# Splitting the first-layernorm transpose evacuation between ScalarE and VectorE by tile parity

A Trainium2 kernel in raw Bass for eight cores, reviewed for correctness before it was run.

## The reference

~~~python
import numpy as np
import jax
import jax.numpy as jnp
def _softmax(x, axis=-1):
    return jax.nn.softmax(x, axis=axis)
def _gelu(x):
    return jax.nn.gelu(x, approximate=True)
def _silu(x):
    return jax.nn.silu(x)
def _sigmoid(x):
    return jax.nn.sigmoid(x)
def _layernorm(x, axis=-1, eps=1e-5):
    m = jnp.mean(x, axis=axis, keepdims=True)
    v = jnp.var(x, axis=axis, keepdims=True)
    return (x - m) / jnp.sqrt(v + eps)
def _scatter_add(tgt, idx, src, axis=0):
    return tgt.at[idx].add(src)
def _segment_sum(src, seg, n):
    return jax.ops.segment_sum(src, seg, n)
kernel_name = 'mk_sandwich_d1_jaxref_1024_98165c'
def setup_inputs(seed: int = 0):
    np.random.seed(seed)
    _w = jnp.asarray
    def _L0_attn_setup():
        import jax, jax.numpy as jnp
        import numpy as np
        DIM = 1024
        STATE_DIM = 256
        SEL_HIDDEN = 512
        BATCH = 4
        SEQ = 4096
        key = jax.random.key(seed)
        ks = jax.random.split(key, 6)
        x = jax.random.normal(ks[0], (BATCH, SEQ, DIM), dtype=jnp.float32)
        W_in = jax.random.normal(ks[1], (STATE_DIM, DIM), dtype=jnp.float32) / np.sqrt(DIM)
        W_sel_in = jax.random.normal(ks[2], (SEL_HIDDEN, DIM), dtype=jnp.float32) / np.sqrt(DIM)
        W_sel_out = jax.random.normal(ks[3], (4 * STATE_DIM, SEL_HIDDEN), dtype=jnp.float32) / np.sqrt(SEL_HIDDEN)
        W_out = jax.random.normal(ks[4], (DIM, STATE_DIM), dtype=jnp.float32) / np.sqrt(STATE_DIM)
        d_param = jnp.ones((STATE_DIM,), dtype=jnp.float32)
        return {'x': x, 'W_in': W_in, 'W_sel_in': W_sel_in, 'W_sel_out': W_sel_out, 'W_out': W_out, 'd_param': d_param}
    _L0_attn_in = _L0_attn_setup()
    def _L0_ffn_setup():
        import jax, jax.numpy as jnp
        import numpy as np
        B, S, D_MODEL, D_HIDDEN = (4, 2048, 1024, 4096)
        def act_quant(x):
            scale = 127.0 / jnp.clip(jnp.max(jnp.abs(x), axis=-1, keepdims=True), 1e-05)
            return jnp.clip(jnp.round(x * scale), -128, 127) / scale
        def weight_quant(w):
            scale = 1.0 / jnp.clip(jnp.mean(jnp.abs(w)), 1e-05)
            return jnp.clip(jnp.round(w * scale), -1, 1) / scale
        def bit_linear(x, w):
            xq = x + jax.lax.stop_gradient(act_quant(x) - x)
            wq = w + jax.lax.stop_gradient(weight_quant(w) - w)
            return jnp.einsum('bsd,hd->bsh', xq, wq)
        def depthwise_conv1d(x_bcl, w, b):
            y = jax.lax.conv_general_dilated(x_bcl, w, window_strides=(1,), padding=[(1, 1)], dimension_numbers=('NCH', 'OIH', 'NCH'), feature_group_count=x_bcl.shape[1])
            return y + b[None, :, None]
        key = jax.random.key(seed)
        ks = jax.random.split(key, 5)
        lim1 = 1.0 / np.sqrt(D_MODEL)
        lim2 = 1.0 / np.sqrt(D_HIDDEN)
        limc = 1.0 / np.sqrt(3.0)
        return {'x': jax.random.normal(ks[0], (B, S, D_MODEL), dtype=jnp.float32), 'w1': jax.random.uniform(ks[1], (D_HIDDEN, D_MODEL), jnp.float32, -lim1, lim1), 'conv_w': jax.random.uniform(ks[2], (D_HIDDEN, 1, 3), jnp.float32, -limc, limc), 'conv_b': jax.random.uniform(ks[3], (D_HIDDEN,), jnp.float32, -limc, limc), 'w2': jax.random.uniform(ks[4], (D_MODEL, D_HIDDEN), jnp.float32, -lim2, lim2)}
    _L0_ffn_in = _L0_ffn_setup()
    _d = {
        "L0_attn_x": _L0_attn_in["x"],
        "L0_attn_W_in": _L0_attn_in["W_in"],
        "L0_attn_W_sel_in": _L0_attn_in["W_sel_in"],
        "L0_attn_W_sel_out": _L0_attn_in["W_sel_out"],
        "L0_attn_W_out": _L0_attn_in["W_out"],
        "L0_attn_d_param": _L0_attn_in["d_param"],
        "L0_ffn_w1": _L0_ffn_in["w1"],
        "L0_ffn_conv_w": _L0_ffn_in["conv_w"],
        "L0_ffn_conv_b": _L0_ffn_in["conv_b"],
        "L0_ffn_w2": _L0_ffn_in["w2"],
    }
    _x0 = _d["L0_attn_x"]
    _d["L0_attn_x"] = jax.random.normal(jax.random.fold_in(jax.random.key(seed), 1), (8, 4096, 1024), dtype=_x0.dtype)
    del _x0
    return _d
def reference(L0_attn_x, L0_attn_W_in, L0_attn_W_sel_in, L0_attn_W_sel_out, L0_attn_W_out, L0_attn_d_param, L0_ffn_w1, L0_ffn_conv_w, L0_ffn_conv_b, L0_ffn_w2):
    def _L0_attn_ref(x, W_in, W_sel_in, W_sel_out, W_out, d_param):
        import jax, jax.numpy as jnp
        import numpy as np
        DIM = 1024
        STATE_DIM = 256
        SEL_HIDDEN = 512
        BATCH = 4
        SEQ = 4096
        u = jnp.einsum('btd,nd->btn', x, W_in)
        sel_h = jax.nn.silu(jnp.einsum('btd,hd->bth', x, W_sel_in))
        gates = jnp.einsum('bth,gh->btg', sel_h, W_sel_out)
        a_raw, b_raw, c_raw, d_raw = jnp.split(gates, 4, axis=-1)
        a = jax.nn.sigmoid(a_raw)
        b = jnp.tanh(b_raw)
        c = jnp.tanh(c_raw)
        dg = jax.nn.sigmoid(d_raw)
        bu = b * u
        aT = jnp.swapaxes(a, 0, 1)
        buT = jnp.swapaxes(bu, 0, 1)
        h0 = jnp.zeros((x.shape[0], W_in.shape[0]), dtype=x.dtype)
        def step(h_prev, ab):
            a_t, bu_t = ab
            h_t = a_t * h_prev + bu_t
            return (h_t, h_t)
        _, hT = jax.lax.scan(step, h0, (aT, buT))
        h = jnp.swapaxes(hT, 0, 1)
        y = c * h + d_param[None, None, :] * dg * u
        return jnp.einsum('btn,dn->btd', y, W_out)
    def _L0_ffn_ref(x, w1, conv_w, conv_b, w2):
        import jax, jax.numpy as jnp
        import numpy as np
        B, S, D_MODEL, D_HIDDEN = (4, 2048, 1024, 4096)
        def act_quant(x):
            scale = 127.0 / jnp.clip(jnp.max(jnp.abs(x), axis=-1, keepdims=True), 1e-05)
            return jnp.clip(jnp.round(x * scale), -128, 127) / scale
        def weight_quant(w):
            scale = 1.0 / jnp.clip(jnp.mean(jnp.abs(w)), 1e-05)
            return jnp.clip(jnp.round(w * scale), -1, 1) / scale
        def bit_linear(x, w):
            xq = x + jax.lax.stop_gradient(act_quant(x) - x)
            wq = w + jax.lax.stop_gradient(weight_quant(w) - w)
            return jnp.einsum('bsd,hd->bsh', xq, wq)
        def depthwise_conv1d(x_bcl, w, b):
            y = jax.lax.conv_general_dilated(x_bcl, w, window_strides=(1,), padding=[(1, 1)], dimension_numbers=('NCH', 'OIH', 'NCH'), feature_group_count=x_bcl.shape[1])
            return y + b[None, :, None]
        h = bit_linear(x, w1)
        h = depthwise_conv1d(h.transpose(0, 2, 1), conv_w, conv_b)
        h = h.transpose(0, 2, 1)
        h = jax.nn.silu(h)
        return bit_linear(h, w2)
    x = L0_attn_x
    x = x + _layernorm(_L0_attn_ref(_layernorm(x, axis=-1), L0_attn_W_in, L0_attn_W_sel_in, L0_attn_W_sel_out, L0_attn_W_out, L0_attn_d_param), axis=-1)
    x = x + _layernorm(_L0_ffn_ref(_layernorm(x, axis=-1), L0_ffn_w1, L0_ffn_conv_w, L0_ffn_conv_b, L0_ffn_w2), axis=-1)
    return x
~~~

## The kernel before

This version passed the check below.

Parts that the change does not touch are left out, as marked.

~~~python
import numpy as np
import concourse.bass as bass
import concourse.mybir as mybir
from collections import deque
from contextlib import ExitStack
from concourse.bass_utils import run_bass_kernel_spmd
from concourse.alu_op_type import AluOpType as OP
F32 = mybir.dt.float32
BF16 = mybir.dt.bfloat16
F8 = mybir.dt.float8e4
AF = mybir.ActivationFunctionType
AX = mybir.AxisListType.X
D = 1024
T_TOK = 4096
HD = 4096
NST = 256
SEL = 512
EPS = 1e-5
RC = 12582912.0
NG = 32
NB = 16
NF = 8
NXS = 11
NH4 = 72
DP = 2048
NP = 16
LAG = 6
class Q:
    OWN = {"v": "dv", "a": "ac", "t": "pe", "g": "gp"}
# ... lines 30 to 33 left out
    def fresh(self, en, toks):
        need = {}
        for t in toks:
            if t is not None and t[1] > max(self.met[en].get(t[0], 0), need.get(t[0], 0)):
                need[t[0]] = t[1]
        self.met[en].update(need)
        return list(need.items())
    def wait(self, en, *toks):
        for s, v in self.fresh(en, toks):
            self.q[en].append(lambda e, S, s=s, v=v: e.wait_ge(S[s], v))
# ... lines 44 to 59 left out
    def dma(self, en, out, in_, sem, *toks, turn=False):
        self.wait(en, *toks, (sem, self.cnt.get(sem, 0)))
        self.cnt[sem] = self.cnt.get(sem, 0) + 16
        kind = {"transpose": True} if turn else {}
# ... lines 64 to 67 left out
def build_program():
    nc = bass.Bass("TRN2", target_bir_lowering=False)
    x_h = nc.dram_tensor("x", [T_TOK, D], F32, kind="ExternalInput").ap()
    winT_h = nc.dram_tensor("winT", [128, 8 * NST], F32, kind="ExternalInput").ap()
    wselT_h = nc.dram_tensor("wselT", [128, 8 * SEL], F32, kind="ExternalInput").ap()
    wsoT_h = nc.dram_tensor("wsoT", [128, 4 * D], F32, kind="ExternalInput").ap()
    woutT_h = nc.dram_tensor("woutT", [128, 2 * D], F32, kind="ExternalInput").ap()
    w1T_h = nc.dram_tensor("w1T", [128, 8 * HD], F32, kind="ExternalInput").ap()
    w2T_h = nc.dram_tensor("w2T", [128, 32 * D], F32, kind="ExternalInput").ap()
    dp_h = nc.dram_tensor("dp", [128, 2], F32, kind="ExternalInput").ap()
    cw_h = nc.dram_tensor("cw", [128, 96], F32, kind="ExternalInput").ap()
    cb_h = nc.dram_tensor("cb", [128, 32], F32, kind="ExternalInput").ap()
    out_h = nc.dram_tensor("out", [T_TOK, D], F32, kind="ExternalOutput").ap()
    x2_h = nc.dram_tensor("x2c", [T_TOK, D], F32, kind="Internal").ap()
# ... lines 82 to 157 left out
    ps = lambda name, cols: st_.enter_context(nc.psum_tensor(name, [128, cols], F32))
    with st_:
# ... lines 160 to 162 left out
        pT1 = ps("pT1", 512)
        pT0b = pT0.ap().bitcast(BF16).rearrange("p (k t) -> p k t", k=8)
        pT1b = pT1.ap().bitcast(BF16).rearrange("p (k t) -> p k t", k=8)
        hp3 = hp.ap().rearrange("p (b t) -> p b t", b=8)
        hs4 = hs.ap().rearrange("p (f c t) -> p f c t", f=2, c=32)
        held3 = held.ap().rearrange("p (c t) -> p c t", c=32)
        h43 = h4.ap().rearrange("p (c t) -> p c t", c=NH4)
        rcc = consts[:, 0:1]
        nrc = consts[:, 3:4]
        one1 = ones[:, 0:1]
        none1 = consts[:, 2:3]
        nhalf = consts[:, 1:2]
        col = {}
        def sc(name, k=0, n=1):
            if (name, k) not in col:
                col[(name, k)] = len(col)
                assert len(col) <= 256
            c = col[(name, k)]
            return sm[:, c:c + n]
        V = lambda f, *t, **kw_: q.op("v", f, *t, **kw_)
        A = lambda f, *t, **kw_: q.op("a", f, *t, **kw_)
        G = lambda f, *t, **kw_: q.op("g", f, *t, **kw_)
        P = lambda f, *t, **kw_: q.op("t", f, *t, **kw_)
        G(lambda e: e.memset(consts[:, 0:1], RC))
        G(lambda e: e.memset(consts[:, 1:2], -0.5))
        G(lambda e: e.memset(consts[:, 2:3], -1.0))
        g_nrc = G(lambda e: e.memset(consts[:, 3:4], -RC))
        t = G(lambda e: e.memset(ones[:, :], 1.0))
        g_idf = G(lambda e: e.affine_select(
            identf[:, :], ones[:, :], [[1, 128]], OP.is_equal, 0.0,
            base=0, channel_multiplier=-1), t)
        q.wait("g", g_idf)
        v_idb = V(lambda e: e.tensor_copy(identb[:, :], identf[:, :]), g_idf)
        d_win = q.dma("g", winT[:, :], winT_h[:, :], "wa0")
        d_wsel = q.dma("g", wselT[:, :], wselT_h[:, :], "wa1")
        d_wso = q.dma("g", wsoT[:, :], wsoT_h[:, :], "wa2")
        Z = lambda n=NG + 2: [None] * n
        x_ld, v_st1, g_nm, g_r1, g_c, a_xn, p_t1, v_t1 = (Z(), Z(), Z(), Z(), Z(), Z(), Z(),
                                                                Z())
        p_u, p_sel, a_u, a_selh, p_bc, p_ad, a_bc, a_ad = (Z(), Z(), Z(), Z(), Z(), Z(), Z(), Z())
        v_bu, v_du, v_ch, v_y = Z(), Z(), Z(), Z()
        p_o, v_st2, g_r2, v_x2, d_x2 = Z(), Z(), Z(), Z(), Z()
        v_mx, a_sq, g_r3, v_a1, a_k, v_xq, p_t2, a_t2 = Z(), Z(), Z(), Z(), Z(), Z(), Z(), Z()
        pT0_free, pT1_free = [None], [None]
        a_junk = [None]
        n_ld = [0]
        def slot(gi):
            return xs[(gi + 6) % NXS]
        def load_x_to(gi):
            while n_ld[0] <= max(gi, min(gi + 2, NXS - 1)):
                load_x(n_ld[0])
                n_ld[0] += 1
        def load_x(gi):
            if gi >= NG:
                return
            old = gi - NXS
            x_ld[gi] = q.dma("sy", slot(gi)[:, 0:D], x_h[128 * gi:128 * (gi + 1), :],
                             "xl%d" % (gi % NXS),
                             *((g_c[old], d_x2[old]) if old >= 0 else ()))
        def cols(name, k, n):
            for j in range(n):
                sc(name, n * k + j)
            at = col[(name, n * k)]
            return sm[:, at:at + n]
        def ln1_stats(gi):
            X, k = slot(gi), gi % 2
            both = cols("bn1", k, 12)
            old = v_st1[gi - 2] if gi >= 2 else None
            V(lambda e: e.bn_stats(both[:, 0:6], X[:, 0:512]), x_ld[gi], old)
            t = V(lambda e: e.bn_stats(both[:, 6:12], X[:, 512:1024]))
            v_st1[gi] = V(lambda e: e.bn_aggr(X[:, D:D + 2], both), t)
        def ln1_chain(gi):
            X, k, nm = slot(gi), gi % 2, nmean[:, gi:gi + 1]
            r1, ee, nb = sc("r1", k), sc("e1", k), sc("nb1", k)
            t = G(lambda e: e.tensor_scalar(ee, X[:, D + 1:D + 2], EPS, None, OP.add), v_st1[gi])
            g_nm[gi] = G(lambda e: e.tensor_scalar(nm, X[:, D:D + 1], -1.0, None, OP.mult))
            t = G(lambda e: e.tensor_tensor(r1, ee, nhalf, OP.pow), t)
            g_r1[gi] = G(lambda e: e.tensor_scalar(nb, nm, r1, None, OP.mult), t, g_nm[gi])
        def ln1_xn(gi):
            a_xn[gi] = A(lambda e: e.activation(
                xn[gi % 2][:, :], slot(gi)[:, 0:D], AF.Identity, bias=sc("nb1", gi % 2),
                scale=sc("r1", gi % 2)), p_t1[gi - 2] if gi >= 2 else None, g_r1[gi])
        def ln1_T(gi):
            q.wait("t", v_idb, a_xn[gi], pT0_free[0])
            for k in range(8):
                p_t1[gi] = P(lambda e, k=k: e.transpose(
                    pT0b[:, k, :], xn[gi % 2][:, 128 * k:128 * (k + 1)], identb[:, :]),
                    inc=(k == 7))
        def ln1_Tev(gi):
            b, s = gi // 2, gi % 2
            dst = xinT[b % 2].ap().rearrange("p (k t) -> p k t", k=8)[:, :, 128 * s:128 * (s + 1)]
            pT0_free[0] = v_t1[gi] = V(lambda e: e.tensor_copy(dst, pT0b[:, :, :]),
                         p_sel[b - 2] if b >= 2 else None, p_t1[gi])
        def usel_mm(b):
            xT = xinT[b % 2]
            q.wait("t", v_t1[2 * b + 1], d_win, pT1_free[0])
            for n in range(2):
                for k in range(8):
                    p_u[b] = P(lambda e, n=n, k=k: e.matmul(
                        pT1[:, 256 * n:256 * (n + 1)],
                        winT[:, 256 * k + 128 * n:256 * k + 128 * (n + 1)],
                        xT[:, 256 * k:256 * (k + 1)], start=(k == 0), stop=(k == 7)),
                        inc=(n == 1 and k == 7))
            q.wait("t", d_wsel, a_bc[b - 1] if b else None)
            for m in range(4):
                for k in range(8):
                    p_sel[b] = P(lambda e, m=m, k=k: e.matmul(
                        pF[:, 256 * m:256 * (m + 1)],
                        wselT[:, 512 * k + 128 * m:512 * k + 128 * (m + 1)],
                        xT[:, 256 * k:256 * (k + 1)], start=(k == 0), stop=(k == 7)),
                        inc=(m == 3 and k == 7))
        def u_ev(b):
            pT1_free[0] = a_u[b] = A(lambda e: e.activation(u_sb[b % 2][:, :], pT1[:, :], AF.Identity),
                                     v_du[b - 2] if b >= 2 else None, p_u[b])
        def selh_ev(b):
            a_selh[b] = A(lambda e: e.activation(selh[:, :], pF[:, 0:1024], AF.Silu),
                          p_ad[b - 1] if b else None, p_sel[b])
        def gates_mm(b):
            def quad(at, order):
                for gi_, m in enumerate(order):
                    for k in range(4):
                        t = P(lambda e, gi_=gi_, m=m, k=k: e.matmul(
                            pF[:, at + 256 * gi_:at + 256 * (gi_ + 1)],
                            wsoT[:, 1024 * k + 128 * m:1024 * k + 128 * (m + 1)],
                            selh[:, 256 * k:256 * (k + 1)], start=(k == 0), stop=(k == 3)),
                            inc=(gi_ == 3 and k == 3))
                return t
            q.wait("t", d_wso, a_selh[b])
            p_bc[b] = quad(0, (2, 3, 4, 5))
            q.wait("t", a_ad[b - 1] if b else None)
            p_ad[b] = quad(1024, (0, 1, 6, 7))
        def bc_ev(b):
            a_bc[b] = A(lambda e: e.activation(bcg[:, :], pF[:, 0:1024], AF.Tanh),
                        v_ch[b - 1] if b else None, p_bc[b])
        def ad_ev(b):
            a_ad[b] = A(lambda e: e.activation(ad[:, :], pF[:, 1024:2048], AF.Tanh, scale=0.5),
                        v_y[b - 1] if b else None, p_ad[b])
        def recur(b):
            par = b % 2
            u, h, ho, y = u_sb[par], hsc[par], hsc[1 - par], ysb[par]
            t_a = V(lambda e: e.tensor_scalar(ad[:, 0:512], ad[:, 0:512], 0.5, 0.5, OP.mult, OP.add),
                    a_ad[b], v_y[b - 1] if b else None)
            v_bu[b] = V(lambda e: e.tensor_tensor(bu[:, :], bcg[:, 0:512], u[:, :], OP.mult),
                        a_bc[b], a_u[b])
            v_du[b] = V(lambda e: e.scalar_tensor_tensor(
                ad[:, 512:1024], ad[:, 512:1024], 1.0, u[:, :], OP.add, OP.mult), a_u[b])
            for n in range(2):
                init = 0.0 if b == 0 else ho[:, 256 * n + 255:256 * n + 256]
                t = V(lambda e, n=n, init=init: e.tensor_tensor_scan(
                    h[:, 256 * n:256 * (n + 1)], ad[:, 256 * n:256 * (n + 1)],
                    bu[:, 256 * n:256 * (n + 1)], init, OP.mult, OP.add), t_a, v_bu[b])
            v_ch[b] = V(lambda e: e.tensor_tensor(ch[:, :], bcg[:, 512:1024], h[:, :], OP.mult), t)
            for n in range(2):
                v_y[b] = V(lambda e, n=n: e.scalar_tensor_tensor(
                    y[:, 256 * n:256 * (n + 1)], ad[:, 512 + 256 * n:512 + 256 * (n + 1)],
                    dp2[:, n:n + 1], ch[:, 256 * n:256 * (n + 1)], OP.mult, OP.add),
                    v_dp2, p_o[2 * b - 3] if b >= 2 else None, v_ch[b], v_du[b])
        def out_mm(gi):
            b, s = gi // 2, gi % 2
            y = ysb[b % 2]
            q.wait("t", a_wout[0], v_y[b], v_x2[gi - 1] if gi else None)
            for n in range(2):
                for jj in range(2):
                    p_o[gi] = P(lambda e, n=n, jj=jj: e.matmul(
                        pO[:, 512 * jj:512 * (jj + 1)],
                        y[:, 256 * n + 128 * s:256 * n + 128 * (s + 1)],
                        woutT[:, 1024 * n + 512 * jj:1024 * n + 512 * (jj + 1)],
                        start=(n == 0), stop=(n == 1)), inc=(n == 1 and jj == 1))
        def out_stats(gi):
            raw, mv = cols("bn2", 0, 12), cols("m2", gi % 2, 2)
            V(lambda e: e.bn_stats(raw[:, 0:6], pO[:, 0:512]),
              v_st2[gi - 1] if gi else None, p_o[gi])
            t = V(lambda e: e.bn_stats(raw[:, 6:12], pO[:, 512:1024]))
            v_st2[gi] = V(lambda e: e.bn_aggr(mv, raw), t)
        def out_chain(gi):
            mv, r2, ee = cols("m2", gi % 2, 2), sc("r2", gi % 2), sc("e2", gi % 2)
            t = G(lambda e: e.tensor_scalar(ee, mv[:, 1:2], EPS, None, OP.add), v_st2[gi])
            g_r2[gi] = G(lambda e: e.tensor_tensor(r2, ee, nhalf, OP.pow), t)
        def out_res(gi):
            X = slot(gi)
            v_x2[gi] = V(lambda e: e.scalar_tensor_tensor(
                X[:, 0:D], pO[:, :], sc("r2", gi % 2), X[:, 0:D], OP.mult, OP.add),
                g_r2[gi], a_xn[gi])
        def store_x2(gi):
            d_x2[gi] = q.dma("sy", x2_h[128 * gi:128 * (gi + 1), :], slot(gi)[:, 0:D],
                             "xo%d" % (gi % NXS), v_x2[gi])
        xq_ld = Z()
        def ln3_center(gi, dst, src, *toks):
            g_c[gi] = G(lambda e: e.tensor_scalar(dst[:, 0:D], src[:, 0:D], nmean[:, gi:gi + 1], one1,
                                                  OP.add, OP.mult),
                        v_x2[gi], xq_ld[gi], g_nm[gi], *toks)
# ... lines 354 to 373 left out
        def quant_k(gi, src):
            a_k[gi] = A(lambda e: e.activation(src[:, 0:D], src[:, 0:D], AF.Identity,
                                               bias=rcc, scale=sc("a1", gi % 2)),
                        v_mx[gi], a_sq[gi], v_a1[gi])
        def quant_x(gi, kq, xqm):
            v_xq[gi] = V(lambda e: e.tensor_scalar(xqm[:, :], kq[:, 0:D], -RC, sc("g1", gi % 2),
                                                   OP.add, OP.mult),
                         p_t2[gi - 1] if gi else None, a_k[gi])
        def quant_T(gi, xqm, bank, free):
            q.wait("t", v_xq[gi], free[0])
            for c in range(8):
                p_t2[gi] = P(lambda e, c=c: e.transpose(
                    bank[:, c, :], xqm[:, 128 * c:128 * (c + 1)], identb[:, :]),
                    inc=(c == 7))
        def quant_Tev(gi, dst, bank, free, *toks):
            free[0] = a_t2[gi] = A(lambda e: e.activation(
                dst.rearrange("p (k t) -> p k t", k=8), bank[:, :, :], AF.Identity),
                p_t2[gi], *toks)
        def turn_x(gi, dst, xqm, *toks):
            p_t2[gi] = a_t2[gi] = q.dma("sy", dst.rearrange("p (k t) -> p k t", k=8), xqm[:, :],
                                        "tx", v_xq[gi], *toks, turn=True)
        v_w1q, v_w2q, v_mean, v_part = Z(34), Z(34), {}, []
        KEEP = [13, 14, 15, 11, 12, 9, 10]
# ... lines 397 to 436 left out
        def mean_end(k):
            at = 64 * k
            q.wait("t", v_part[k], pT1_free[0])
            t = P(lambda e: e.matmul(pT1[:, 0:1], ones[:, :], wsum[:, at + NP:at + NP + 1],
                                     start=True, stop=True))
            pT1_free[0] = t = V(lambda e: e.tensor_scalar(
                wcons[:, 2 * k:2 * k + 1], pT1[:, 0:1], 1.0 / (D * HD), 1e-5, OP.mult, OP.max), t)
            v_mean[k] = V(lambda e: e.reciprocal(wcons[:, 2 * k + 1:2 * k + 2],
# ... lines 445 to 448 left out
        late = []
        def rounded(dst, buf, scale, on, put, *toks):
            src = buf[0]
            if on != "a":
# ... lines 453 to 455 left out
            else:
                t = A(lambda e: e.activation(src[:, :], src[:, :], AF.Identity, bias=rcc, scale=scale),
                      buf[3], v_mean[0], v_mean.get(1))
            def sign():
                put(A(lambda e: e.activation(dst, src[:, :], AF.Sign, bias=nrc, saturate=False),
                      t, *toks))
            late.append(sign)
        def abs_sum(c, S_, on_v, *toks):
            if on_v:
                return V(lambda e: e.tensor_reduce(c, S_[:, :], AX, OP.add,
                                                   apply_absolute_value=True), *toks)
            a_junk[0] = A(lambda e: e.activation(junk8[:, :], S_[:, :], AF.Abs, accum_out=c,
                                              saturate=False),
                          a_junk[0], *toks, attach=False)
            return a_junk[0]
        pass1 = ["a"]
        def weight_work():
            sums, kept, q_read, last_c = [], {}, {}, []
            for k, (h, p) in enumerate(steps):
                while late:
                    late.pop(0)()
                issue(k + 6)
                assert issued[0] > k
                at = source(k)
                if h in (0, 2):
                    buf = staged[k]
                    t = abs_sum(wsum[:, 32 * h + p:32 * h + p + 1], buf[0], False, buf[3])
                    sums.append(t)
                    if h == 0 and p in KEEP:
                        kept[p] = (buf, at)
                    else:
                        release(buf, at, t)
                elif h == 1:
                    buf, at = kept[p] if p in KEEP else (staged[k], at)
                    def put1(t, p=p, buf=buf, at=at):
                        v_w1q[p] = t
                        if at == "q":
                            q_read[p] = t
                        release(buf, at, t)
                    rounded(w1q[:, DP * p:DP * (p + 1)], buf, wcons[:, 1:2], pass1[0], put1,
                            q_read.get(13 + p // 4))
                else:
                    def put2(t, p=p, buf=staged[k], at=at):
                        v_w2q[2 * p] = v_w2q[2 * p + 1] = t
                        release(buf, at, t)
                    rounded(w2q[:, DP * p:DP * (p + 1)], staged[k], wcons[:, 3:4], pass1[0], put2,
                            s_last[p // 4])
                if p == (10, 15)[h // 2] and len(sums) == NP:
                    mean_begin(sums, h // 2)
                    sums = []
                if v_xq[3] and not last_c:
                    pool["c"].append((stgC[2], "wc2", v_xq[3]))
                    last_c.append(k)
                yield
            while late:
                late.pop(0)()
            yield
        def center_wout():
            for n in range(2):
                c = sc("wom", n)
                t = V(lambda e, n=n, c=c: e.reduce_sum(c, wo_f[n][:, :], AX), d_wo[n])
                t = V(lambda e, c=c: e.tensor_scalar(c, c, -1.0 / D, None, OP.mult), t)
                a_wout[0] = A(lambda e, n=n, c=c: e.activation(
                    woutT[:, D * n:D * (n + 1)], wo_f[n][:, :], AF.Identity, bias=c), t)
        a_wout, wo_f, d_wo = [None], (kqA[0], stgC[2][:, 0:D]), []
        load_x(0)
        load_x(1)
        n_ld[0] = 2
        d_small = [q.dma("sy", dp2[:, :], dp_h[:, :], "sm0"),
                   q.dma("sy", cwt[:, :], cw_h[:, :], "sm1"),
                   q.dma("sy", cbt[:, :], cb_h[:, :], "sm2")]
        v_dp2 = V(lambda e: e.tensor_scalar_mul(dp2[:, :], dp2[:, :], 0.5), d_small[0])
        q.wait("a", g_nrc)
        work = weight_work()
        grp = lambda n: n if 0 <= n < NG else None
        first4 = lambda g: g if g is not None and g < 4 else None
        def half_step(H):
            gT, go = grp(H - 1), grp(H - 6)
            gc, gs, gk, gq = [first4(grp(H - d)) for d in (7, 8, 9, 10)]
            bu_ = (H - 3) // 2 if H % 2 == 1 and 0 <= (H - 3) // 2 < NB else None
            bg = (H - 4) // 2 if H % 2 == 0 and 0 <= (H - 4) // 2 < NB else None
            br = (H - 5) // 2 if H % 2 == 1 and 0 <= (H - 5) // 2 < NB else None
            load_x_to(H + 2)
            if H == 1:
                for n in range(2):
                    d_wo.append(q.dma("sy", wo_f[n][:, :], woutT_h[:, D * n:D * (n + 1)],
                                      "wa%d" % (3 + n)))
            if grp(H - 7) is not None:
                store_x2(H - 7)
            if go is not None:
                out_mm(go)
            if gT is not None:
                ln1_T(gT)
            if H < NG:
                ln1_stats(H)
                ln1_chain(H)
            if go is not None:
                out_stats(go)
                out_chain(go)
            if gT is not None:
                ln1_Tev(gT)
            if H == 4:
                center_wout()
            if len(v_part) - 1 not in v_mean and v_part:
                mean_end(len(v_part) - 1)
            if gk is not None:
                quant_k(gk, kqA[gk % 2])
            if gs is not None:
                ln3_sq(gs, kqA[gs % 2], junk)
            next(work, None)
            if bu_ is not None:
                usel_mm(bu_)
                u_ev(bu_)
            if bg is not None:
                gates_mm(bg)
                bc_ev(bg)
            if H < NG:
                ln1_xn(H)
            if gq is not None:
                quant_T(gq, xqmA, pT0b, pT0_free)
                quant_Tev(gq, xqT0[:, D * gq:D * (gq + 1)], pT0b, pT0_free)
            if gs is not None:
                ln3_max(gs, kqA[gs % 2])
                ln3_chain(gs)
            if br is not None:
                recur(br)
            if go is not None:
                out_res(go)
            if gk is not None:
                quant_x(gk, kqA[gk % 2], xqmA)
            if gs is not None:
                ln3_fin(gs)
            if gc is not None:
                ln3_center(gc, kqA[gc % 2], slot(gc), v_xq[gc - 2] if gc >= 2 else a_wout[0])
            if H < 8 or H % 4 == 3:
                next(work, None)
            if bu_ is not None:
                selh_ev(bu_)
            if bg is not None:
                ad_ev(bg)
        for H in range(NG + 3):
            half_step(H)
        NW = 32 * NF
        p_w1, a_ev, a_bt, v_ts, v_stt, v_cv, a_si, v_mm = (Z(NW), Z(NW), Z(NW), Z(NW), Z(NW),
                                                         Z(NW), Z(NW), Z(NW))
        g_re, g_sv = Z(NW // 4), Z(NW // 4)
        v_q, p_w2 = Z(NW), Z(NW + 8)
        v_bc2, v_amax, v_g2 = Z(NF + 1), Z(NF + 1), Z(NF + 1)
        x2_ld, d_out = Z(NG + 2), Z(NG + 2)
        v_fs, g_fc, a_fa, g_fo = Z(NG + 2), Z(NG + 2), Z(NG + 2), Z(NG + 2)
        def bankW1(n):
            return pF[:, 512 * (n % 4):512 * (n % 4 + 1)] if n < 32 else \
                pO[:, 512 * (n % 2):512 * (n % 2 + 1)]
        pairW2 = [pF[:, 0:1024], pF[:, 1024:2048]]
        def ring(n):
            return n % NH4
        def load_x2q(gi):
            if gi < NG:
                xq_ld[gi] = q.dma("sy", x2q[gi % 2][:, :], x2_h[128 * gi:128 * (gi + 1), :],
                                  "xq%d" % (gi % 2), *((v_xq[gi - 2],) if gi >= 6 else (
                                      d_x2[NG - 7], d_x2[NG - 6], p_t1[NG - 1], p_ad[NB - 1])))
        def w1_mm(n):
            f, c = n // 32, n % 32
            xT = xqT[f % 2].ap().rearrange("p (g k t) -> p g k t", g=4, k=8)
            if n in (32, 33):
                q.wait("t", a_si[25], a_si[27])
            q.wait("t", a_t2[4 * f + 3], v_x2[NG - 1] if n in (32, 33) else
                   a_ev[n - 4] if 4 <= n < 32 else a_ev[n - 2] if n > 33 else None)
            for k in range(8):
                p_w1[n] = P(lambda e, k=k: e.matmul(
                    bankW1(n), w1q[:, HD * k + 128 * c:HD * k + 128 * (c + 1)],
                    xT[:, :, k, :], start=(k == 0), stop=(k == 7)),
                    inc=(k == 7))
        def evac(n):
            a_ev[n] = A(lambda e: e.activation(hp3[:, n % 8, 2:514], bankW1(n), AF.Identity),
                        *((v_stt[n - 8], a_bt[n - 8], g_sv[n // 4 - 2]) if n >= 8 else ()), p_w1[n])
        g_z = [None]
        def restore(s):
            f, c, b = s // 8, 4 * (s % 8), 4 * (s % 2)
            g_re[s] = G(lambda e: e.tensor_copy(hp3[:, b:b + 4, 0:2], hs4[:, (f + 1) % 2, c:c + 4, :]),
                        *((v_stt[4 * s - 5], a_bt[4 * s - 5], v_stt[4 * s - 6], a_bt[4 * s - 6])
                          if s >= 2 else ()),
                        g_sv[s - 8] if f else g_z[0])
        def save(s):
            f, c, b = s // 8, 4 * (s % 8), 4 * (s % 2)
            g_sv[s] = G(lambda e: e.tensor_copy(hs4[:, f % 2, c:c + 4, :], hp3[:, b:b + 4, 512:514]),
                        g_re[s - 8] if f else None, a_ev[4 * s + 3])
        def on_pe(n):
            return 4 < n < 44 and n % 2 == 1
        p_cv, v_dg = Z(NW), Z(NW)
        cwp2 = cwp.ap().rearrange("p (j s) -> p j s", s=2)
        def split_taps():
            t = V(lambda e: e.tensor_copy(cwp2[:, :, 0], cwt[:, :]), p_o[NG - 1])
            v_cwp[0] = V(lambda e: e.tensor_tensor(cwp2[:, :, 1], cwt[:, :], cwp2[:, :, 0],
                                                   OP.subtract), t)
        v_cwp = [None]
        def diagonals(n):
            d = n // 2 % 4
            v_dg[n] = V(lambda e: e.tensor_tensor(
                dg[d][:, :].rearrange("p (s t) -> p s t", s=6),
                identb[:, :].unsqueeze(1).to_broadcast([128, 6, 128]),
# ... lines 657 to 661 left out
        def conv_pe(n):
            free = (v_x2[NG - 1] if n < 9 else a_si[n - 4] if n < 28 else a_ev[n // 2 + 14] if n < 36
                    else a_si[n - 4] if n < 40 else a_si[n - 12])
            q.wait("t", v_dg[n], a_ev[n], g_re[n // 4], free)
            for j in range(6):
                p_cv[n] = P(lambda e, j=j: e.matmul(
# ... lines 668 to 670 left out
        def tap1(n):
            c = n % 32
            used = n - 3
            while on_pe(used):
                used -= 3
            a_bt[n] = A(lambda e: e.activation(bt[n % 3][:, :], hp3[:, n % 8, 1:513], AF.Identity,
                                               scale=cwt[:, 3 * c + 1:3 * c + 2]),
                        v_cv[used] if used >= 0 else None, a_ev[n], g_re[n // 4])
        def on_act(n):
            return n >= 28 and n % 2 == 1 or 28 <= n < 44
        def conv0(n):
            c, H_ = n % 32, h43[:, ring(n), :]
            old = n - NH4
            free = p_w2[32 * (old // 32) + 24 + (old % 32) // 4] if old >= 0 else None
            if on_act(n):
                v_ts[n] = A(lambda e: e.activation(
                    H_, hp3[:, n % 8, 0:512], AF.Identity, bias=cbt[:, c:c + 1],
                    scale=cwt[:, 3 * c:3 * c + 1]), free, g_re[n // 4], a_ev[n])
            else:
                v_ts[n] = V(lambda e: e.tensor_scalar(
                    H_, hp3[:, n % 8, 0:512], cwt[:, 3 * c:3 * c + 1], cbt[:, c:c + 1],
                    OP.mult, OP.add), free, g_re[n // 4], a_ev[n])
        def conv2(n):
            c, H_ = n % 32, h43[:, ring(n), :]
            v_stt[n] = V(lambda e: e.scalar_tensor_tensor(
                H_, hp3[:, n % 8, 2:514], cwt[:, 3 * c + 2:3 * c + 3], H_, OP.mult, OP.add), v_ts[n])
        def conv1(n):
            H_ = h43[:, ring(n), :]
# ... lines 699 to 702 left out
        def silu(n):
            if on_pe(n):
                H_ = h43[:, ring(n - 1), :]
# ... lines 706 to 727 left out
        def absmax_T(f):
            q.wait("t", v_amax[f], v_sc[f - 1] if f else None)
            for g in range(4):
                p_am[f] = P(lambda e, g=g: e.transpose(
                    pT0b[:, g, :], amax[:, 128 * g:128 * (g + 1)], identb[:, :]), inc=(g == 3))
        def cols4(name, f):
            c = [sc(name, 4 * (f % 2) + g) for g in range(4)]
            at = col[(name, 4 * (f % 2))]
            return sm[:, at:at + 4]
        def scales(f):
            mab, inv, s2, g2 = [cols4(n, f) for n in ("mab2", "inv2", "sc2", "g2")]
            t = V(lambda e: e.tensor_reduce(mab, pT0b[:, 0:4, :], AX, OP.max), p_am[f])
            t = V(lambda e: e.tensor_scalar(mab, mab, 1e-5, None, OP.max), t)
            t2 = V(lambda e: e.reciprocal(inv, mab), t)
            V(lambda e: e.tensor_scalar(g2, mab, wcons[:, 2:3], 1.0 / 127.0, OP.mult, OP.mult))
            v_g2[f] = v_sc[f] = V(lambda e: e.tensor_scalar(s2, inv, 127.0, None, OP.mult), t2)
        def bcast(f):
            s2 = cols4("sc2", f)
            q.wait("t", v_sc[f], pT1_free[0])
            for g in range(4):
                p_bc2[f] = P(lambda e, g=g: e.matmul(
                    pT1[:, 128 * g:128 * (g + 1)], s2[:, g:g + 1].to_broadcast([128, 128]),
                    identf[:, :], start=True, stop=True), inc=(g == 3))
            pT1_free[0] = v_bc2[f] = V(lambda e: e.tensor_copy(bc2[f % 2][:, :], pT1[:, :]),
                         v_q[32 * (f - 2) + 31] if f >= 2 else None, p_bc2[f])
        def piece(m):
# ... lines 754 to 764 left out
        def quant_rnd(m):
            dst = held3[:, 4 * m:4 * m + 4, :] if m < 8 else piece(m)
            v_q[m] = V(lambda e: e.tensor_scalar(dst, piece(m), RC, -RC, OP.add, OP.add),
                       q_tok[m])
        HELD = NG - 4
        def group(Gx):
            return Gx if Gx < HELD else Gx - 1
        def w2_mm(m):
            Gx, j = m // 8, m % 8
            f, g = group(Gx) // 4, group(Gx) % 4
            pb = pairW2[Gx % 2]
            q.wait("t", v_hxq[0] if Gx == HELD else v_q[8 * group(Gx) + j],
                   *(v_w2q[4 * j:4 * j + 4] if Gx == 1 else ()),
                   a_si[39] if Gx == 1 else a_si[43] if Gx == 2 else None,
# ... lines 779 to 815 left out
        def fin_apply(Gx):
            k = Gx % 2
            pb, Y, X2 = pairW2[Gx % 2], yev[Gx % 2], x2r
            a_fa[Gx] = A(lambda e: e.activation(
                Y[:, :], pb, AF.Identity, bias=sc("bF", k), scale=sc("rF", k)),
                *(d_out[Gx - 2] if Gx >= 3 else [fin_ready[0]]), g_fc[Gx])
            g_fo[Gx] = G(lambda e: e.tensor_tensor(Y[:, :], Y[:, :], X2[:, 0:D], OP.add),
# ... lines 823 to 826 left out
        def fin_end():
# ... lines 828 to 830 left out
            for n in range(2):
                h = slice(512 * n, 512 * (n + 1))
                toks.append(A(lambda e, h=h: e.activation(
                    Y[:, h], pb[:, h], AF.Identity, bias=sc("bF", k), scale=sc("rF", k)),
                    *d_out[Gx - 2], g_fc[Gx]))
            for n in range(2):
# ... lines 837 to 844 left out
        def last_hidden():
# ... lines 846 to 856 left out
            t1 = P(lambda e: e.matmul(pT1[0:1, 0:128], mc, identf[:, :], start=True, stop=True),
                   t1, pT1_free[0])
            yield
            m1, i1, s1, g1 = [sc(n)[0:1, :] for n in ("mabx", "invx", "scx", "g2x")]
# ... lines 861 to 867 left out
            yield
            pT1_free[0] = t2 = V(lambda e: e.tensor_copy(mc, pT1[:, 0:1]), t2)
            t2 = V(lambda e: e.tensor_scalar(X0, X0, mc, RC, OP.mult, OP.add), t2)
            v_hxq[0] = V(lambda e: e.tensor_scalar(held3[:, :, 0], X0, -RC, None, OP.add), t2, v_q[7])
# ... lines 872 to 879 left out
        for en in ("v", "a", "g"):
            q.wait(en, *done_a)
        g_z[0] = G(lambda e: e.memset(hs4[:, 1, :, :], 0.0))
        q.wait("t", a_bc[NB - 1], a_ad[NB - 1], *v_w1q[0:NP])
        w1_mm(0)
        w1_mm(1)
        for n in range(NW + 32 + LAG + 8):
# ... lines 887 to 939 left out
            mx = n - 3 if n % 2 == 0 and 0 <= n - 3 < NW else None
            if mq is not None:
                quant_mul(mq)
            if cv is not None and not on_act(cv):
                conv0(cv)
            if n == 2:
                split_taps()
            if on_pe(n + 1):
                diagonals(n + 1)
            if mx is not None:
                minmax(mx, 0)
            if mq is not None:
                quant_rnd(mq)
            if cv is not None:
                conv2(cv)
            if mx is not None:
                minmax(mx, 1)
            if cv is not None:
                conv1(cv)
            if n == 1:
# ... lines 960 to 969 left out
            if n == 31:
                q.wait("v", v_w2q[31], *d_x2[NG - 5:NG])
                q.wait("a", *d_x2[NG - 5:NG])
                q.wait("sy", *done_a, v_x2[NG - 1], p_o[NG - 1])
            if n == 32:
                load_x2(1)
# ... lines 976 to 989 left out
        fin_end()
        q.wait("sy", *q.all())
        sems = {s: st_.enter_context(nc.semaphore(s)) for s in q.cnt}
        with nc.Block() as block:
# ... lines 994 to 1052 left out
~~~

## The change

The first phase normalises each 128-token tile, transposes it on TensorE into `pT0`, and copies the result out of PSUM into `xinT`. That copy ran on VectorE for every tile. The change hands even tiles to ScalarE as an `Identity` activation, placed after the step's weight work, and keeps odd tiles on VectorE to relieve VectorE. `usel_mm` now waits on both halves of `xinT`, because two engines produce them.

~~~diff
--- before.py
+++ after.py
@@ -250,13 +250,17 @@
                     inc=(k == 7))
         def ln1_Tev(gi):
             b, s = gi // 2, gi % 2
             dst = xinT[b % 2].ap().rearrange("p (k t) -> p k t", k=8)[:, :, 128 * s:128 * (s + 1)]
-            pT0_free[0] = v_t1[gi] = V(lambda e: e.tensor_copy(dst, pT0b[:, :, :]),
-                         p_sel[b - 2] if b >= 2 else None, p_t1[gi])
+            free = p_sel[b - 2] if b >= 2 else None
+            if s:
+                v_t1[gi] = V(lambda e: e.tensor_copy(dst, pT0b[:, :, :]), free, p_t1[gi])
+            else:
+                v_t1[gi] = A(lambda e: e.activation(dst, pT0b[:, :, :], AF.Identity), free, p_t1[gi])
+            pT0_free[0] = v_t1[gi]
         def usel_mm(b):
             xT = xinT[b % 2]
-            q.wait("t", v_t1[2 * b + 1], d_win, pT1_free[0])
+            q.wait("t", v_t1[2 * b], v_t1[2 * b + 1], d_win, pT1_free[0])
             for n in range(2):
                 for k in range(8):
                     p_u[b] = P(lambda e, n=n, k=k: e.matmul(
                         pT1[:, 256 * n:256 * (n + 1)],
@@ -551,9 +555,9 @@
                 ln1_chain(H)
             if go is not None:
                 out_stats(go)
                 out_chain(go)
-            if gT is not None:
+            if gT is not None and gT % 2 == 1:
                 ln1_Tev(gT)
             if H == 4:
                 center_wout()
             if len(v_part) - 1 not in v_mean and v_part:
@@ -562,8 +566,10 @@
                 quant_k(gk, kqA[gk % 2])
             if gs is not None:
                 ln3_sq(gs, kqA[gs % 2], junk)
             next(work, None)
+            if gT is not None and gT % 2 == 0:
+                ln1_Tev(gT)
             if bu_ is not None:
                 usel_mm(bu_)
                 u_ev(bu_)
             if bg is not None:
~~~

## The check

The check is the build for the chip, then a run in the instruction-level simulator with its race detector on. The run must end, and the outputs must be finite and agree with the reference within bounds. The ways it can end:

A. it passes
B. a data race: two accesses to the same memory (SBUF, PSUM or DRAM) that nothing orders, a PSUM bank conflict among them
C. a semaphore race: a wait that different increments can meet, or an increment or clear that is not ordered with a wait and can change what the wait sees
D. deadlock or hang: instructions wait on each other for ever, whether the build finds the cycle, the simulator stops, or the run times out
E. NaN or inf turns up in an output or on the way
F. wrong values: finite, but they differ from the reference by more than the check allows
G. a read of memory that was never written or still holds another tile's data, or an access out of bounds
H. the build refuses the kernel: no space, an operand or instruction that the hardware rules do not allow, or a check of the builder such as low-precision accumulation
I. the chip stops the program with an error

## The review, before the run

**xinT, data.** Even tiles are written by ScalarE and odd tiles by VectorE, in disjoint 128-column halves. The reader waits for both: `q.wait("t", v_t1[2 * b], v_t1[2 * b + 1], d_win, pT1_free[0])`. Reuse is covered on either engine by `p_sel[b - 2]`; `p_u[b-2]` is earlier on TensorE. Safe.

**pT0.** `ln1_T` waits `pT0_free[0]`, which is set to whichever token the evacuation produced. For an even tile the evacuation moves past `next(work, None)` but still precedes `quant_T` in the same step, so the chain through H = 10..13 holds. No two engines share the bank at once.

**Operands.** The ScalarE copy from bf16 PSUM has the same form as `quant_Tev`, which already passed. The last `pT0` evacuation, tile 31, is odd and stays on VectorE.

**Deadlock and counts.** Every awaited token is emitted earlier in program order, so emission order is a valid schedule. Each op still returns its own engine's token.

**Scalars `r1` and `nb1`.** This is the place to trust least. GpSimd writes them in `ln1_chain(gi)` at column `gi % 2`. ScalarE reads them in `ln1_xn(gi)` as `bias=sc("nb1", gi % 2), scale=sc("r1", gi % 2)`. Tile gi therefore overwrites what `a_xn[gi-2]` reads.

`ln1_chain` names no ScalarE token. Its waits are `v_st1[gi]`, `g_nm[gi]` and its own chain. The write-after-read was ordered only indirectly: `a_xn[gi-2]` → `p_t1[gi-2]` → VectorE `v_t1[gi-2]` in step gi-1 → VectorE `v_st1[gi]` → GpSimd. For even tiles the change removes the VectorE link.

Looking for another link, tile by tile:

- Odd gi: `v_t1[gi-2]` is still on VectorE. Ordered.
- Even gi ≥ 6: in step gi-1 VectorE runs `recur((gi-6)/2)`, which waits `a_ad`. That token comes from the end of step gi-2, after `ln1_xn(gi-2)` in ScalarE's queue. Ordered.
- gi = 2: before `v_st1[2]`, VectorE has run only setup and the stats of tiles 0 and 1. It has waited on no ScalarE or TensorE token. GpSimd has waited only on VectorE and itself in the code shown. Nothing orders its write of `r1[0]` and `nb1[0]` after `a_xn[0]` reads them.
- gi = 4: VectorE's newest knowledge of ScalarE comes from `v_t1[1]` in step 2, through `p_t1[1]`, and reaches only `a_xn[1]`. Step 3 has no `recur` (br = -1), and `mean_end` needs sixteen sums first. `a_xn[2]` is unordered against the write.

This is reachable in time. In step 0 ScalarE queues an `abs_sum` of a 1 MiB weight piece ahead of `ln1_xn(0)`. The x loads through tile 4 are issued before that step's work. VectorE and GpSimd can finish tile 2's statistics while ScalarE is still on the weight piece. Tile 0 would then be scaled with tile 2's statistics. The Trainium skill's architecture page says engines run in parallel and synchronise only through semaphores, so emission order does not help.

A hidden weight-staging DMA issued from GpSimd could carry a ScalarE token early enough, but the visible plain fp32 loads of this kind (`wo_f`, x) go through `sy`. `abs_sum` is always called with `on_v` False, so weight work adds no VectorE wait on ScalarE here either.

**Other ordering through the moved copy.** `bn1` columns are VectorE-only with a wait on `v_st1[gi - 2]`. `nmean` has one column per tile. `r2` is protected because `v_st2[gi]` follows `out_res(gi-2)` on VectorE. `xn` reuse waits `p_t1[gi - 2]`. `ysb`, `u_sb`, `pT1` and `pO` have explicit tokens. Safe.

**Numerics.** A bf16 copy through `Identity` should match the VectorE copy.

Chances: A 14%, B 76%, C 1%, D 1%, E 1%, F 5%, G 1%, H 1%, I 0%.

Forecast: B.

## The result

The version failed with a data race.

~~~text
RaceCondition: Single-core race (core 0)
READ(sm_55) without proper synchronization with prior op WRITE(sm_55) which is Pool instruction #25, but this READ is only synchronized with Pool instructions through #17.
Prior Instruction I-11084 :  PL TensorScalarPtr wait:S[gp]>=17 out=[dt.float32@sm_55_set+14:[[256, 128], [1, 1]]] in=[dt.float32@nmean_54_set+2:[[32, 128], [1, 1]], dt.float32@sm_55_set+12:[[256, 128], [1, 1]]] op0=AluOpType.mult reverse0=False op1=AluOpType.bypass reverse1=False apply_transpose=False is_tensor_scalar_addr=False is_scalar_tensor_tensor=False is_tensor_tensor_scan=False negate_second_output=False  update:S[gp]++1
Current Instruction I-3150 : ACT Activation wait:S[gp]>=10 out=[dt.bfloat16@xn0_77_set:[[1024, 128], [1, 1024]]] in=[dt.float32@xs6_72_set:[[1026, 128], [1, 1024]], dt.float32@sm_55_set+14:[[256, 128], [1, 1]], dt.float32@sm_55_set+12:[[256, 128], [1, 1]], 0] func=ActivationFunctionType.Identity  update:S[ac]++1
~~~

## The repair

A later version passed the same check. Against the failing version:

~~~diff
--- before.py
+++ after.py
@@ -230,19 +230,20 @@
             old = v_st1[gi - 2] if gi >= 2 else None
             V(lambda e: e.bn_stats(both[:, 0:6], X[:, 0:512]), x_ld[gi], old)
             t = V(lambda e: e.bn_stats(both[:, 6:12], X[:, 512:1024]))
             v_st1[gi] = V(lambda e: e.bn_aggr(X[:, D:D + 2], both), t)
         def ln1_chain(gi):
             X, k, nm = slot(gi), gi % 2, nmean[:, gi:gi + 1]
             r1, ee, nb = sc("r1", k), sc("e1", k), sc("nb1", k)
             t = G(lambda e: e.tensor_scalar(ee, X[:, D + 1:D + 2], EPS, None, OP.add), v_st1[gi])
             g_nm[gi] = G(lambda e: e.tensor_scalar(nm, X[:, D:D + 1], -1.0, None, OP.mult))
-            t = G(lambda e: e.tensor_tensor(r1, ee, nhalf, OP.pow), t)
+            t = G(lambda e: e.tensor_tensor(r1, ee, nhalf, OP.pow), t,
+                  a_xn[gi - 2] if gi >= 2 else None)
             g_r1[gi] = G(lambda e: e.tensor_scalar(nb, nm, r1, None, OP.mult), t, g_nm[gi])
         def ln1_xn(gi):
             a_xn[gi] = A(lambda e: e.activation(
                 xn[gi % 2][:, :], slot(gi)[:, 0:D], AF.Identity, bias=sc("nb1", gi % 2),
                 scale=sc("r1", gi % 2)), p_t1[gi - 2] if gi >= 2 else None, g_r1[gi])
         def ln1_T(gi):
             q.wait("t", v_idb, a_xn[gi], pT0_free[0])
             for k in range(8):
                 p_t1[gi] = P(lambda e, k=k: e.transpose(
~~~

## Why

The fault is a write-after-read on two scalar columns. For tile 2 against tile 0, its only ordering ran through an instruction that the change moved to another engine.

`ln1_chain(gi)` on GpSimd writes `sc("r1", k)` and `sc("nb1", k)` with `k = gi % 2`. `ln1_xn(gi)` on ScalarE reads them as scale and bias. Tile 2 therefore writes the columns that tile 0 reads, but `ln1_chain` names no ScalarE token.

Before the change the order held indirectly:

- `ln1_T(0)` waited for `a_xn[0]`.
- The VectorE evacuation `v_t1[0]`, in step 1, waited for `p_t1[0]`.
- `v_st1[2]` followed it in VectorE's queue.
- Tile 2's chain on GpSimd waited for `v_st1[2]`.

After the change, even tiles are evacuated by `v_t1[gi] = A(lambda e: e.activation(dst, pT0b[:, :, :], AF.Identity), free, p_t1[gi])`. In the lines shown, VectorE then reaches `v_st1[2]` without waiting on anything that follows `a_xn[0]`.

The message identifies this pair:

- **Columns.** `cols("bn1", 0, 12)` takes columns 0 to 11 of `sm`. `ln1_chain(0)` then takes r1 = 12, e1 = 13, nb1 = 14. The write to `sm_55_set+14` is nb1 of parity 0, and its input `nmean_54_set+2` is tile 2's column. The read uses `xs6`, which is `xs[(0 + 6) % 11]`, and `xn0`, as `ln1_xn(0)` does.
- **Counts.** Six GpSimd setup operations come first, then four per chain. Tile 0 takes 7 to 10, tile 1 takes 11 to 14, and tile 2 takes 15 to 18, with r1 at 17 and nb at 18. The reader's `wait:S[gp]>=10` is `g_r1[0]`, and the writer's `wait:S[gp]>=17` is tile 2's r1. The tool's #17 and #25 lie eight apart, which is two chains of four.

The reader's wait reaches only tile 0's own write. The checker met tile 2's write before tile 0's read, so in that run tile 0 would have taken tile 2's bias. Tile 2's r1 write comes just before nb in the same queue and has the same hazard with the scale operand; the write that the message reports goes to column 14.

The repair adds `a_xn[gi - 2] if gi >= 2 else None` to the operation that writes r1. The nb write waits for that operation through `t`, so one token protects both columns. The two earlier operations need none: ScalarE does not read `e1`, and `nmean` has a column per tile. The token is emitted two steps before the chain that waits for it, and the later version passed.

This is a cure, since GpSimd now waits until the reader has finished. It covers every tile from 2 on, and with it the ScalarE evacuation stays. The extra wait in `usel_mm`, the `pT0_free` rewrite and the new call position have no part in the repair.

The evidence does not settle these points:

- why ScalarE was late;
- whether tile 4 against tile 2 would be reported next (not run; the visible lines leave it unordered too);
- whether the output would have left its bounds;
- why the tool's Pool numbers stand seven above the semaphore count.

## On a chip

The fault could do harm on a chip: if ScalarE falls behind, tile 0 is normalised with tile 2's scale or bias, and the wrong values pass into the recurrence. This rests on the code and on the Trainium skill's architecture page, which says engines run in parallel and synchronise only through semaphores; no chip run is shown, so how often the timing would occur is open.

## The review in hindsight

The review named the fault, the tile pair and the letter. The deciding step was to treat the moved copy as a link in other orderings, beyond being a producer of `xinT`. It wrote out the old chain from `a_xn[gi-2]` through `v_t1[gi-2]` to GpSimd, removed the VectorE link, and looked for a substitute for odd tiles, even tiles from 6 on, tile 4 and tile 2. Tile 2 is the pair that the tool reported.

The timing argument is weaker than the ordering argument. It says that in step 0 ScalarE queues an `abs_sum` ahead of `ln1_xn(0)`. The visible code bears that out, since any other kind of first entry in `steps` would make `rounded` look up `v_mean[0]` before it exists. How long ScalarE waits there is not shown, and the message does not say what delayed ScalarE. The forecast did not need it, because the missing order is enough for a data race.

The claim about tile 4 holds for the visible code, but lines left out could order that pair, and it was not run.

## What to carry to other kernels

When an operation moves to another engine, list every ordering that passed through its place in the old engine's queue, as well as the tokens for the data it produces. For each small buffer reused every second trip, look for a wait in the writer on the last read by each engine that reads it; if there is none, find the chain that stands in for it and check it trip by trip, the first trips especially. Later stages may supply a substitute chain only once the pipeline has filled, so an order that holds in steady state may be absent at the start.
